# A change to a kernel

A Trainium2 kernel in raw Bass. Each change is traced through the code before it is run; then its result is given, and at the end why.

## The inputs

From the reference program:

~~~python
kernel_name = 'mk_decoder_postln_d1_seqx_r4_eae3f8'
~~~

The reference program's inputs, by name, type and shape:

~~~text
x: float32 [64, 128, 256]
ctx_768: float32 [64, 128, 192]
L0_attn_time_decay: float32 [256]
L0_attn_time_first: float32 [256]
L0_attn_Wk: float32 [256, 256]
L0_attn_Wv: float32 [256, 256]
L0_attn_Wr: float32 [256, 256]
L0_attn_Wo: float32 [256, 256]
L0_attn_ln_gamma: float32 [256]
L0_attn_ln_beta: float32 [256]
L0_xattn_Wq: float32 [256, 512]
L0_xattn_Wk: float32 [192, 512]
L0_xattn_Wv: float32 [192, 512]
L0_xattn_Wout: float32 [512, 256]
L0_xattn_bout: float32 [256]
L0_ffn_group_centroids: float32 [8, 256]
L0_ffn_expert_centroids: float32 [32, 256]
L0_ffn_bias: float32 [32]
L0_ffn_wg: float32 [32, 256, 512]
L0_ffn_wu: float32 [32, 256, 512]
L0_ffn_wd: float32 [32, 512, 256]
L0_ffn_sg: float32 [256, 512]
L0_ffn_su: float32 [256, 512]
L0_ffn_sd: float32 [512, 256]
~~~

## The kernel

This version passes the check below. Parts that the changes do not touch are left out, as marked.

~~~python
from contextlib import ExitStack
import concourse.bass as bass
from concourse import mybir
F32 = mybir.dt.float32
F32R = mybir.dt.float32r
I32 = mybir.dt.int32
U32 = mybir.dt.uint32
ALU = mybir.AluOpType
ACT = mybir.ActivationFunctionType
AX = mybir.AxisListType
P = 128
B, T, D = 64, 128, 256
TG = 4
NG = B // TG
GW = TG * T
GX = TG * D
DC = D // P
CD, CC = 192, 96
HEADS, DH = 8, 64
INNER = HEADS * DH
IC = INNER // P
HID = 512
HC = HID // P
E, G, K = 32, 8, 4
# ... lines 25 to 28 left out
SETW = TI * RT
# ... lines 30 to 41 left out
def apart(eng, past):
    eng.sem_inc(past, 1)
ONE = 1
DMA = 16
def begin(eng, *counts, dma=()):
    for c in counts:
        eng.sem_inc(c, ONE)
    for c in dma:
        eng.sem_inc(c, DMA)
class Parts:
    def __init__(self, nc, ctx, tag):
        self.nc, self.ctx, self.tag = nc, ctx, tag
    def sb(self, name, shape, dt=F32):
        return self.ctx.enter_context(self.nc.sbuf_tensor(self.tag + name, shape, dt))
    def bank(self, name):
        return self.ctx.enter_context(self.nc.psum_tensor(self.tag + name, [P, 512], F32))
    def sem(self, name):
        return self.ctx.enter_context(self.nc.semaphore(self.tag + name))
def setup_stage(nc, k, dram):
    with ExitStack() as ctx:
# ... lines 62 to 72 left out
        with nc.Block() as block:
# ... lines 74 to 109 left out
            def _(dve):
# ... lines 111 to 113 left out
                dve.memset(k.wkv_in[:], 0.0).then_inc(table, 1)
                dve.wait_ge(table, 2)
                dve.wait_ge(sig, 2)
                for c in range(DC):
                    dve.tensor_scalar(k.decay[:, c, :], ones[:], k.td[:, c:c + 1], None, ALU.mult).then_inc(table, 1)
                    dve.wait_ge(table, 5 + 3 * c)
                    dve.tensor_tensor_scan(k.decay[:, c, :], k.decay[:, c, :], zero[:], 1.0, ALU.mult, ALU.add).then_inc(table, 1)
                    dve.wait_ge(table, 6 + 3 * c)
                    dve.memset(k.decay[:, c, T - 1:T], 0.0).then_inc(table, 1)
# ... lines 123 to 135 left out
            def _(pe):
                pe.wait_ge(ident, 1)
                pe.wait_ge(cent, 4)
                for c in range(DC):
# ... lines 140 to 145 stand in the diff
        w = {n: p.sb("w" + n, [P, DC, D]) for n in "kvro"}
        xn, xnt = p.sb("xn", [P, TG, D]), p.sb("xnt", [P, DC, GW])
        sr, kv = p.sb("sr", [P, DC, GW]), p.sb("kv", [P, DC, GW])
        kc = p.sb("kc", [P, DC, GW])
        run, y = p.sb("run", [P, DC, GW]), p.sb("y", [P, DC, GW])
# ... lines 151 to 158 left out
        w_in, x_in = p.sem("w_in"), p.sem("x_in")
        stat_rdy, mv_rdy, ve_rdy, rs_rdy, off_rdy = (p.sem(n) for n in ("stat", "mv", "ve", "rs", "off"))
        xn_rdy, t_done, xnt_rdy = p.sem("xn"), p.sem("t_done"), p.sem("xnt")
        kvr_done, kv_rdy, sr_rdy = p.sem("kvr"), p.sem("kv"), p.sem("sr")
        w_rdy, run_rdy, wkv_rdy, y_rdy = p.sem("w"), p.sem("run"), p.sem("wkv"), p.sem("y")
        o_done, h_rdy, stat2_rdy, mv2_rdy = p.sem("o_done"), p.sem("h"), p.sem("stat2"), p.sem("mv2")
# ... lines 165 to 175 left out
        with nc.Block() as block:
            @block.sync
            def _(sp):
                begin(sp, dma=(x_in, w_in,))
                sp.dma_start(grouped(rows(k.x, 0)), dram["x"].rearrange("b t d -> t b d")[:, 0:TG, :]).then_inc(x_in, 16)
                for n in "kvro":
                    sp.dma_start(w[n][:], dram["w" + n].rearrange("(c p) n -> p c n", p=P)).then_inc(w_in, 16)
                with sp.Fori(1, NG) as g:
# ... lines 184 to 189 stand in the diff
                def turn(g):
                    pe.wait_ge(xn_rdy, ONE + g + 1)
# ... lines 192 to 211 left out
                def mix(g, h):
                    if h == 0:
                        pe.wait_ge(y_rdy, ONE + DC * (g + 1))
                    if at_least(g, 1):
                        pe.wait_ge(h_rdy, ONE + 2 * (g - 1) + h + 1)
# ... lines 217 to 236 left out
            def _(act):
# ... lines 238 to 245 left out
                def turned(g):
# ... lines 247 to 385 left out
class Plan:
# ... lines 387 to 389 left out
        self.ones, self.upto, self.whole = (p.sb(n, [P, E]) for n in ("p_ones", "upto", "whole"))
# ... lines 391 to 399 left out
    def make(self, dve, bank):
        taken, n_items, more, ones = self.taken, self.n_items, self.more, self.ones
        upto, whole, item = self.upto, self.whole, self.item
# ... lines 403 to 416 left out
        for part in range(PARTS):
# ... lines 418 to 428 left out
            then(dve.tensor_copy(col_i[:, 2:3], upto[:, E - 1:E]))
            dve.tensor_scalar(col_i[:, 3:4], upto[:, E - 1:E], -1.0, None, ALU.add).then_inc(self.listed, 1)
# ... lines 431 to 436 left out
          .then_inc(self.plan_in, 16)
        sp.wait_ge(self.plan_in, 32)
# ... lines 439 to 451 stand in the diff
        ntop = [p.sb(f"ntop{i}", [P, HEADS]) for i in range(2)]
# ... lines 453 to 458 left out
        zero = p.sb("zero", [P, D])
        rxs, rxt = p.sb("rxs", [P, TG, D]), p.sb("rxt", [P, DC, GW])
# ... lines 461 to 471 left out
        pos, kept, posc = p.sb("pos", [P, TG, K]), p.sb("kept", [P, TG, K]), p.sb("posc", [P, TG, K])
# ... lines 473 to 475 left out
        zero_rdy, filled = p.sem("zero_rdy"), p.sem("filled")
        bank_a = [p.bank(f"a{i}") for i in range(2)]
# ... lines 478 to 485 stand in the diff
        v_done, ot_rdy, o_done, h_rdy = p.sem("v_done"), p.sem("ot"), p.sem("o_done"), p.sem("h")
        xb_rdy, stat_rdy, mv_rdy, ve_rdy = p.sem("xb"), p.sem("stat"), p.sem("mv"), p.sem("ve")
        rs_rdy, x2_rdy, x2_out, xs_rdy = p.sem("rs"), p.sem("x2"), p.sem("x2_out"), p.sem("xs")
        rxs_rdy, nms_rdy, nrm_rdy, ex_rdy = p.sem("rxs"), p.sem("nms"), p.sem("nrm"), p.sem("ex")
        step, mask_rdy, slot_rdy, dif_rdy = p.sem("step"), p.sem("mask"), p.sem("slot"), p.sem("dif")
        posc_rdy, hand_rdy, scattered, tok_rdy = p.sem("posc"), p.sem("hand"), p.sem("scattered"), p.sem("tok")
        COUNTED = K + TG
        blank_rdy, blanked, half_rdy = p.sem("blank_rdy"), p.sem("blanked"), p.sem("half_rdy")
# ... lines 494 to 500 left out
        def held(h, kind):
            if not isinstance(h, int):
                return True
            return {"rt": 2 <= h < NG + 2, "rs": 2 <= h < NG + 2, "rp": 3 <= h < NG + 3}.get(kind, h < NG)
# ... lines 505 to 509 left out
        def before(h, i):
            if isinstance(h, int):
                return sum(bank == i for n in range(h) for _, _, bank in whole(n))
            return h * FULL[i] - (3 * FULL[i] - before(3, i))
        def upto(h, kind, m):
# ... lines 515 to 521 stand in the diff
            def two(i):
                for par in (1, 0):
# ... lines 524 to 533 left out
        def is_last(g, b):
            return isinstance(g, int) and g == NG - 1 and b == TG - 1
# ... lines 536 to 548 stand in the diff
                sp.wait_ge(zero_rdy, 1)
                def store(g):
                    sp.dma_start(k.out_d[bass.ds(g * FILLED, FILLED), :].rearrange("(p n) d -> p n d", p=P),
                                 zero[:, None, :].to_broadcast([P, FILLED // P, D])).then_inc(filled, 16)
                    sp.wait_ge(x2_rdy, ONE + g + 1)
                    sp.dma_start(k.x2_d[bass.ds(g * GW, GW), :].rearrange("(b t) d -> t b d", b=TG),
                                 grouped(rows(k.x, g))).then_inc(x2_out, 16)
# ... lines 556 to 565 stand in the diff
                with sp.Fori(2, (NG - 2) // 2) as i:
                    turnover(i)
# ... lines 568 to 570 left out
                sp.wait_ge(x2_out, DMA + 16 * NG)
                sp.wait_ge(filled, DMA + 16 * NG)
                sp.wait_ge(blanked, DMA + 16)
            @block.tensor
            def _(pe):
                begin(pe, *a_done, s_done, t_done, v_done, o_done)
                def fill(g, par, b, f):
                    for kind, m, i in jobs(g, b, f):
                        out = bank_a[i]
                        pe.wait_ge(a_out[i], ONE + before(g, i) + upto(g, kind, m) - 1)
                        if kind == "t":
                            pe.wait_ge(xs_rdy, ONE + g + 1)
                            for j in range(TG):
                                last = pe.transpose(out[:, j * P:(j + 1) * P], xs[:, j, m * P:(m + 1) * P], k.ident[:])
                        elif kind == "q":
# ... lines 586 to 604 stand in the diff
                                last = pe.transpose(out[:, j * P:(j + 1) * P], rxs[:, j, m * P:(m + 1) * P], k.ident[:])
                        elif kind == "rs":
                            pe.wait_ge(a_out[0], ONE + before(g, 0) + upto(g, "rt", 0))
                            pe.wait_ge(a_out[1], ONE + before(g, 1) + upto(g, "rt", 1))
                            for j in range(TG):
                                for c in range(DC):
                                    last = pe.matmul(out[:, j * (G + E):(j + 1) * (G + E)], rxt[:, c, j * T:(j + 1) * T],
                                                     k.cent[:, c, :], start=(c == 0), stop=(c == DC - 1))
                        else:
                            pe.wait_ge(mask_rdy, ONE + COUNTED * (g - 3 + 1))
                            pe.matmul(out[:, 0:TG * E], k.before[:], mask[:].rearrange("p t e -> p (t e)"),
# ... lines 616 to 618 left out
                        last.then_inc(a_done[i], 1)
                def scores(g, par, b):
                    s = g * TG + b
                    if b == 0:
                        pe.wait_ge(a_out[0], ONE + before(g, 0) + upto(g, "k", 2))
                        pe.wait_ge(a_out[1], ONE + before(g, 1) + upto(g, "k", 3))
                    pe.wait_ge(e_rdy, ONE + s)
# ... lines 626 to 632 left out
                def turned(s, b):
# ... lines 634 to 639 left out
                def out_rows(s):
                    pe.wait_ge(ot_rdy, ONE + s + 1)
                    pe.wait_ge(h_rdy, ONE + s)
# ... lines 643 to 645 left out
                def weigh(g, par, b):
                    s = g * TG + b
                    if b == 0:
                        pe.wait_ge(a_out[0], ONE + before(g, 0) + upto(g, "v", 2))
                        pe.wait_ge(a_out[1], ONE + before(g, 1) + upto(g, "v", 3))
                    pe.wait_ge(t_out, ONE + 2 * s + 2)
                    pe.wait_ge(ot_rdy, ONE + s)
                    for m in range(IC):
                        for r in range(2):
                            h = 2 * m + r
                            last = pe.matmul(bank_v[r * DH:(r + 1) * DH, m * T:(m + 1) * T],
                                             vv[par][:, b, h * DH:(h + 1) * DH], prob_t[:, r * IC + m, :],
                                             start=True, stop=True)
                    last.then_inc(v_done, 1)
                def slot(g, par, b):
# ... lines 661 to 664 left out
                    turned(s, b)
                    if not isinstance(s, int) or s:
                        out_rows(s - 1)
# ... lines 668 to 675 stand in the diff
                scores(0, 0, 0)
                groups(pe, slot)
                out_rows(B - 1)
                for h in (NG + 1, NG + 2):
                    for b in range(TG):
                        for f in range(3):
                            fill(h, 0, b, f)
# ... lines 683 to 695 stand in the diff
                    act.wait_ge(dif_rdy, ONE + r + 1)
                    act.activation(ex[:], dif[:], ACT.Exp).then_inc(ex_rdy, 1)
                def weights(s, b):
                    act.wait_ge(nb_rdy, ONE + s + 1)
                    if not isinstance(s, int) or s >= 2:
                        act.wait_ge(t_done, ONE + 2 * (s - 1))
                        act.wait_ge(rden_rdy, ONE + s - 1)
                    for r in range(2):
                        for m in range(IC):
                            h = r * IC + m
                            last = act.activation(prob[b % 2][:, h, :], bank_s[r][:, m * T:(m + 1) * T], ACT.Exp,
                                                  bias=ntop[b % 2][:, h:h + 1], accum_out=den[b % 2][:, h:h + 1])
                    last.then_inc(e_rdy, 1)
                def turned(s):
                    act.wait_ge(v_done, ONE + s)
                    for r in range(2):
                        act.wait_ge(t_done, ONE + 2 * s + r + 1)
                        act.activation(prob_t[:, r * IC:(r + 1) * IC, :],
                                       bank_t[r][:].rearrange("p (m t) -> p m t", m=IC), ACT.Copy).then_inc(t_out, 1)
                def normed(g):
                    act.wait_ge(nms_rdy, ONE + g + 1)
# ... lines 717 to 719 left out
                    last.then_inc(x2_rdy, 1)
                def slot(g, par, b):
                    s = g * TG + b
                    if b == 1 and (not isinstance(g, int) or g >= 2):
                        gate_exp(g - 2)
                    emptied(g + 1, 1 - par, b, 0)
# ... lines 726 to 739 stand in the diff
                for b in range(TG):
                    for f in range(3):
                        emptied(NG + 1, 0, b, f)
                gate_exp(NG - 1)
# ... lines 744 to 750 stand in the diff
                pool.wait_ge(half_rdy, 1)
                def stage(g):
# ... lines 753 to 758 stand in the diff
                    pool.tensor_scalar(ve[:], mv[:, :, 1], EPS, None, ALU.add).then_inc(ve_rdy, 1)
                    pool.tensor_scalar(nms[:], mv[:, :, 0], -1.0, None, ALU.mult).then_inc(ve_rdy, 1)
                    pool.tensor_scalar(dvar[:], mv[:, :, 1], float(D), None, ALU.mult).then_inc(ve_rdy, 1)
                    pool.wait_ge(ve_rdy, ONE + 3 * (g + 1))
                    if not first:
                        pool.wait_ge(x2_rdy, ONE + g)
                    pool.tensor_tensor(rs[:], ve[:], k.mhalf[:], ALU.pow).then_inc(rs_rdy, 1)
                    pool.wait_ge(rs_rdy, ONE + g + 1)
                    pool.tensor_tensor(off[:], nms[:], rs[:], ALU.mult).then_inc(nms_rdy, 1)
                def norms(g, first=False):
                    pool.tensor_tensor(dvr[:], dvar[:], rs[:], ALU.mult).then_inc(nrm_rdy, 1)
                    pool.wait_ge(nrm_rdy, ONE + 3 * g + 1)
                    pool.tensor_tensor(dvrr[:], dvr[:], rs[:], ALU.mult).then_inc(nrm_rdy, 1)
                    pool.wait_ge(nrm_rdy, ONE + 3 * g + 2)
                    if not first:
                        pool.wait_ge(step, ONE + STEPS * (g - 1) + INVERTED)
                    pool.tensor_tensor(nrm[:], dvrr[:], r_half[:], ALU.pow).then_inc(nrm_rdy, 1)
                    pool.wait_ge(x2_rdy, ONE + g + 1)
                    if not first:
                        for i in range(2):
                            pool.wait_ge(a_done[i], ONE + before(g + 1, i) + upto(g + 1, "rt", i))
                        apart(pool, k.past_pool)
                    pool.tensor_copy(rxs[:], grouped(rows(k.x, g))).then_inc(rxs_rdy, 1)
# ... lines 782 to 796 left out
                def scatter(r, batches, paced):
                    for j in batches:
                        if j == 0:
                            pool.wait_ge(slot_rdy, ONE + r + 1)
                            pool.wait_ge(tok_rdy, ONE + r)
                            pool.wait_ge(blanked, DMA + 16)
# ... lines 803 to 812 left out
                    if TG - 1 in batches:
                        pool.wait_ge(scattered, 16 * TG * K * (r + 1))
                        apart(pool, k.past_pool)
                        pool.tensor_scalar(k.tok[:], k.tok[:], float(GW), None, ALU.add).then_inc(tok_rdy, 1)
                def around(g):
                    after = not isinstance(g, int)
                    if after or g + 2 < NG:
                        for i in range(2):
                            pool.wait_ge(a_done[i], ONE + before(g + 1, i) + upto(g + 1, "t", i))
                        apart(pool, k.past_pool)
# ... lines 823 to 828 stand in the diff
                        counted(g - 2)
                    if after or g >= 1:
                        norms(g - 1, not after and g == 1)
                    if after or g >= 3:
                        scatter(g - 3, (3,), after or g < NG)
# ... lines 834 to 839 stand in the diff
                for g in range(4):
                    around(g)
# ... lines 842 to 846 left out
                scatter(NG - 2, (2, 3), False)
                counted(NG - 1)
# ... lines 849 to 854 stand in the diff
                    def __init__(self, r, done):
                        self.r, self.done = r, done
                    def __call__(self, ins):
# ... lines 858 to 860 left out
                def inverse_norms(r):
                    then = Steps(r, 0)
                    dve.wait_ge(nrm_rdy, ONE + 3 * (r + 1))
# ... lines 864 to 866 left out
                def choose_groups(r):
                    then = Steps(r, INVERTED)
                    h = r + 2
                    dve.wait_ge(a_out[0], ONE + before(h, 0) + upto(h, "rs", 0))
# ... lines 871 to 909 left out
                def place(r):
                    then = Steps(r, CHOSEN)
                    h = r + 3
                    dve.wait_ge(a_out[0], ONE + before(h, 0) + upto(h, "rp", 0))
                    then(dve.tensor_scalar(base[:], esel[:], float(ES), None, ALU.mult))
                    dve.wait_ge(ex_rdy, ONE + r + 1)
# ... lines 916 to 919 left out
                    then(dve.tensor_scalar(kept[:], pos[:], float(CAP), None, ALU.is_lt))
                    gates = k.gate[:, bass.ds(r * TG * K, TG * K)].rearrange("p (t q) -> p t q", t=TG)
                    dve.tensor_tensor(gates, dif[:], kept[:], ALU.mult)
                    then(dve.tensor_scalar(far[:], kept[:], -1.0, -float(FAR), ALU.add, ALU.mult))
                    then(dve.tensor_tensor(far[:], far[:], pos[:], ALU.add))
                    dve.wait_ge(tok_rdy, ONE + r)
                    dve.tensor_tensor(slot_i[:], far[:], base[:], ALU.add).then_inc(slot_rdy, 1)
                    dve.tensor_scalar(posc[:], pos[:], float(CAP - 1), None, ALU.min).then_inc(posc_rdy, 1)
                    dve.wait_ge(posc_rdy, ONE + r + 1)
# ... lines 929 to 936 stand in the diff
                            inverse_norms(g - 2)
                        dve.wait_ge(a_done[0], ONE + before(g, 0) + upto(g, kind, m))
                        bank = bank_a[0]
                        if kind == "rs":
                            done = dve.tensor_tensor(sc[:], bank[:, 0:TG * (G + E)].rearrange("p (t e) -> p t e", t=TG),
                                                     rn[:, :, None].to_broadcast([P, TG, G + E]), ALU.mult)
                        elif kind == "rp":
                            done = dve.tensor_tensor(hit[:], hot[:], bank[:, 0:TG * E]
                                                     .rearrange("p (t e) -> p t e", t=TG)[:, :, None, :]
                                                     .to_broadcast([P, TG, K, E]), ALU.mult)
# ... lines 947 to 953 stand in the diff
                    s = g * TG + b
                    dve.wait_ge(o_done, ONE + s + 1)
                    dve.wait_ge(xb_rdy, ONE + g + 1)
                    row = k.x[:, bass.ds(s * D, D)]
                    dve.tensor_tensor(row, bank_o[:, 0:D], row, ALU.add).then_inc(h_rdy, 1)
                    dve.wait_ge(h_rdy, ONE + s + 1)
                    apart(dve, k.past_dve)
                    dve.bn_stats(stat[:, b, :], row).then_inc(stat_rdy, 1)
                    dve.wait_ge(stat_rdy, ONE + s + 1)
                    if b == 0 and (not isinstance(g, int) or g):
                        dve.wait_ge(ve_rdy, ONE + 3 * g)
                    apart(dve, k.past_dve)
                    last = dve.bn_aggr(mv[:, b, :], stat[:, b, :])
                    if b == TG - 1:
                        last.then_inc(mv_rdy, 1)
                def largest(s, b):
# ... lines 970 to 974 left out
                    last.then_inc(nb_rdy, 1)
                def shares(s, b):
                    dve.wait_ge(e_rdy, ONE + s + 1)
                    dve.reciprocal(rden[:], den[b % 2][:]).then_inc(rden_rdy, 1)
                    dve.wait_ge(rden_rdy, ONE + s + 1)
                    for r in range(2):
                        part_ = prob[b % 2][:, r * IC:(r + 1) * IC, :]
                        dve.tensor_tensor(part_, part_, rden[:, r * IC:(r + 1) * IC, None].to_broadcast([P, IC, T]),
                                          ALU.mult).then_inc(n_rdy, 1)
                def slot(g, par, b):
# ... lines 985 to 989 left out
                    if not isinstance(s, int) or s:
                        finish(g - 1, TG - 1) if b == 0 else finish(g, b - 1)
                    emptied(g + 1, 1 - par, b, 1)
                    if b == 3 and (not isinstance(g, int) or g >= 1):
                        choose_groups(g - 1)
                    if b == 0 and (not isinstance(g, int) or g >= 2):
                        choose_experts(g - 2)
                    if b == 2 and (not isinstance(g, int) or g >= 2):
                        place(g - 2)
# ... lines 999 to 1004 stand in the diff
                largest(0, 0)
# ... lines 1006 to 1017 left out
def split_product(pe, out, chunks):
    last = None
    for n, ((lh, ll), (rh, rl)) in enumerate(chunks):
        for t, (a, b) in enumerate(((lh, rh), (lh, rl), (ll, rh))):
            last = pe.matmul(out, a, b, start=(n == 0 and t == 0), stop=(n == len(chunks) - 1 and t == 2))
    return last
def expert_stage(nc, k, dram):
    with ExitStack() as ctx:
# ... lines 1026 to 1029 left out
        wg = [[p.sb(f"wg{i}{h}", [P, DC, HID], F32R) for h in "hl"] for i in range(2)]
        wu = [[p.sb(f"wu{i}{h}", [P, DC, HID], F32R) for h in "hl"] for i in range(2)]
        wd = [[p.sb(f"wd{i}{h}", [P, HC, D], F32R) for h in "hl"] for i in range(2)]
        tok = [p.sb(f"tok{i}", [RT, TI], I32) for i in range(2)]
        xg = [p.sb(f"xg{i}", [RT, TI, D]) for i in range(2)]
        xt = [p.sb(f"xt{h}", [P, DC, SETW], F32R) for h in "hl"]
        sg = [p.sb(f"sg{i}", [P, SETW]) for i in range(2)]
        hid = [p.sb(f"hid{i}", [P, SETW]) for i in range(2)]
        ht = [[p.sb(f"ht{i}{h}", [P, HC, SETW], F32R) for h in "hl"] for i in range(2)]
# ... lines 1039 to 1045 left out
        t_done, xh_rdy, xl_rdy = p.sem("t_done"), p.sem("xh"), p.sem("xl")
        g_done, u_done, d_done = p.sem("g_done"), p.sem("u_done"), p.sem("d_done")
        sg_rdy, hid_rdy, hh_rdy, hl_rdy = p.sem("sg"), p.sem("hid"), p.sem("hh"), p.sem("hl")
        wh_rdy, wl_rdy, out_rdy = p.sem("wh"), p.sem("wl"), p.sem("out")
# ... lines 1050 to 1072 left out
        with nc.Block() as block:
# ... lines 1074 to 1166 left out
            def _(pe):
# ... lines 1168 to 1177 left out
                def up(w, a):
                    pe.wait_ge(xl_rdy, ONE + DC * (w + 1))
                    pe.wait_ge(wl_rdy, ONE + HC * (w + 1))
                    for m in range(HC):
                        job = HC * w + m
                        for wt, bank, used, done in ((wg, bank_g, sg_rdy, g_done), (wu, bank_u, hid_rdy, u_done)):
                            if at_least(job, 2):
                                pe.wait_ge(used, ONE + job - 1)
                            cols = slice(m * P, (m + 1) * P)
# ... lines 1187 to 1218 left out
            def _(act):
                begin(act, xh_rdy, sg_rdy, hh_rdy, wh_rdy, dh_rdy)
                def weights_high(w, par, i, m):
                    raw, high, c = PIECES[m]
                    if m in (0, 2):
                        act.wait_ge((g_in if m == 0 else u_in)[par], DMA + 16 * (i + 1))
                        if at_least(w, 2):
                            act.wait_ge(u_done, ONE + HC * (w - 1))
                    act.activation(high[par][0][:, c, :], raw[par][:, c, :], ACT.Copy).then_inc(wh_rdy, 1)
# ... lines 1228 to 1233 left out
                def turned(w):
# ... lines 1235 to 1268 left out
            def _(dve):
                begin(dve, xl_rdy, hid_rdy, hl_rdy, wl_rdy, out_rdy)
                dve.sem_inc(out_rdy, 2 * NP)
                def weights_low(w, par, m):
                    raw, parts, c = PIECES[m]
                    dve.wait_ge(wh_rdy, ONE + HC * w + m + 1)
                    dve.tensor_tensor(parts[par][1][:, c, :], raw[par][:, c, :], parts[par][0][:, c, :].bitcast(F32),
                                      ALU.subtract).then_inc(wl_rdy, 1)
                def turned(w):
# ... lines 1278 to 1320 left out
def combine_stage(nc, k, dram):
    with ExitStack() as ctx:
        p = Parts(nc, ctx, "f_")
        raw = [p.sb("raw_g", [P, DC, HID]), p.sb("raw_u", [P, DC, HID]), p.sb("raw_d", [P, HC, D])]
        wg, wu, wd = ([p.sb(f"w{n}{h}", raw[i].shape, F32R) for h in "hl"] for i, n in enumerate("gud"))
# ... lines 1326 to 1328 left out
        xs = [p.sb(f"xs{i}", [P, TG, D]) for i in range(2)]
        xt = [p.sb(f"xt{h}", [P, DC, GW], F32R) for h in "hl"]
        sg, hid = ([p.sb(f"{n}{i}", [P, GW]) for i in range(2)] for n in ("sg", "hid"))
        ht = [p.sb(f"ht{h}", [P, HC, GW], F32R) for h in "hl"]
# ... lines 1333 to 1338 left out
        w_in, idx_rdy = p.sem("w_in"), p.sem("idx")
        xs_in = [p.sem(f"xs_in{i}") for i in range(2)]
        row_in = [p.sem(f"row_in{i}") for i in range(2)]
        wh_rdy, wl_rdy, xl_rdy, hh_rdy, hl_rdy = (p.sem(n) for n in ("wh", "wl", "xl", "hh", "hl"))
        t_done, xh_rdy, g_done, u_done = p.sem("t_done"), p.sem("xh"), p.sem("g_done"), p.sem("u_done")
        sg_rdy, hid_rdy, d_done, sum_rdy = p.sem("sg"), p.sem("h"), p.sem("d_done"), p.sem("sum")
        add_rdy, stat_rdy, mv_rdy, ve_rdy = p.sem("add"), p.sem("stat"), p.sem("mv"), p.sem("ve")
        rs_rdy, res_rdy = p.sem("rs"), p.sem("res")
# ... lines 1347 to 1349 left out
        with nc.Block() as block:
# ... lines 1351 to 1404 left out
            def _(pe):
# ... lines 1406 to 1413 left out
                def up(g):
                    pe.wait_ge(xl_rdy, ONE + DC * (g + 1))
                    for m in range(HC):
                        job = HC * g + m
                        cols = slice(m * P, (m + 1) * P)
# ... lines 1419 to 1448 left out
            def _(act):
                begin(act, xh_rdy, sg_rdy, hh_rdy)
                act.sem_inc(sg_rdy, 1)
                def turned(g):
# ... lines 1453 to 1478 left out
            def _(dve):
# ... lines 1480 to 1483 left out
                def turned(g):
# ... lines 1485 to 1518 left out
                def group(g, a, i):
                    before = (g - 1, 1 - a, i if a else i - 1)
# ... lines 1521 to 1539 left out
                    for h in range(2):
                        dve.wait_ge(d_done, ONE + 2 * g + h + 1)
                        dve.tensor_tensor(res[a][:, 2 * h:2 * h + 2, :],
                                          bank_d[h][:].rearrange("p (t d) -> p t d", t=2),
                                          xs[a][:, 2 * h:2 * h + 2, :], ALU.add).then_inc(sum_rdy, 1)
                for i, w in enumerate((wg, wu, wd)):
                    dve.wait_ge(wh_rdy, i + 1)
                    dve.tensor_tensor(w[1][:], raw[i][:], w[0][:].bitcast(F32), ALU.subtract).then_inc(wl_rdy, 1)
# ... lines 1548 to 1561 left out
def build(nc, dram):
    with ExitStack() as ctx:
        def sb(name, shape, dt=F32):
            return ctx.enter_context(nc.sbuf_tensor(name, shape, dt))
        k = Kept()
# ... lines 1567 to 1574 stand in the diff
        k.gate, k.slot = sb("gate", [P, B * K]), sb("slot", [P, B * K], I32)
        k.past_dve, k.past_pool, k.past_sp = (ctx.enter_context(nc.semaphore(f"past_{n}")) for n in ("dve", "pool", "sp"))
        k.x2_d = nc.dram_tensor("x2_rows", [B * T, D], F32).ap()
        k.out_d = nc.dram_tensor("expert_rows", [SLOTS + SETW, D], F32).ap()
# ... lines 1579 to 1587 stand in the diff
_AS_THEY_ARE = {
    "x": "x", "td": "L0_attn_time_decay", "tf": "L0_attn_time_first", "gam": "L0_attn_ln_gamma",
    "bet": "L0_attn_ln_beta", "wq": "L0_xattn_Wq", "wxk": "L0_xattn_Wk", "wxv": "L0_xattn_Wv",
    "wout": "L0_xattn_Wout", "bout": "L0_xattn_bout", "gcen": "L0_ffn_group_centroids",
# ... lines 1592 to 1594 left out
_TRANSPOSED = {"wk": "L0_attn_Wk", "wv": "L0_attn_Wv", "wr": "L0_attn_Wr", "wo": "L0_attn_Wo"}
def kernel(**inputs):
# ... lines 1597 to 1604 left out
    dram = {n: nc.dram_tensor(f"in_{n}", a.shape, mybir.dt.from_np(a.dtype), kind="ExternalInput").ap()
            for n, a in arrays.items()}
    dram["out"] = nc.dram_tensor("out_rows", (B, T, D), F32, kind="ExternalOutput").ap()
# ... lines 1608 to 1610 left out
~~~

## The check

Each version is built for the chip and then run in the instruction-level simulator with its race detector on. The run must end, and the outputs must be finite and agree with the reference within bounds. A version can fail by a data race, a semaphore race, a deadlock, NaN or inf, wrong values, a read of memory that it has not written, or a refusal by the build. The simulator fills memory that was never written with NaN and refuses most reads of bytes that still belong to an earlier tile.

## Change 1, to the kernel above

~~~diff
--- before.py
+++ after.py
@@ -140,6 +140,11 @@
                     last = pe.transpose(tp[:, c * (G + E):(c + 1) * (G + E)], cen[:, c * P:(c + 1) * P],
                                         k.ident[0:G + E, 0:G + E])
                 last.then_inc(cen_t, 1)
+def load_context(sp, k, dram, g):
+    cols = bass.ds(g * GW, GW)
+    sp.dma_start(k.ctx_raw[:, 0, :], dram["ctx"][0:P, cols]).then_inc(k.c_in, 16)
+    for side in range(2):
+        sp.dma_start(k.ctx_raw[side * DH:(side + 1) * DH, 1, :], dram["ctx"][P:CD, cols]).then_inc(k.c_in, 16)
 def mixer_stage(nc, k, dram):
     with ExitStack() as ctx:
         p = Parts(nc, ctx, "m_")
@@ -184,6 +189,14 @@
                     sp.wait_ge(x_in, DMA + 16 * g)
                     sp.dma_start(grouped(rows(k.x, g)),
                                  dram["x"].rearrange("b t d -> t b d")[:, bass.ds(g * TG, TG), :]).then_inc(x_in, 16)
+                sp.dma_start(k.turned["q"][:, 0:DC, :], dram["wq"].rearrange("(c p) n -> p c n", p=P)).then_inc(k.wp_in, 16)
+                load_context(sp, k, dram, 0)
+                for n in "kv":
+                    sp.dma_start(k.turned[n][:, 0, :], dram["wx" + n][0:P, :]).then_inc(k.wp_in, 16)
+                    for side in range(2):
+                        sp.dma_start(k.turned[n][side * DH:(side + 1) * DH, 1, :], dram["wx" + n][P:CD, :])\
+                          .then_inc(k.wp_in, 16)
+                sp.dma_start(k.wo[:], dram["wout"].rearrange("(c p) n -> p c n", p=P)).then_inc(k.wp_in, 16)
             @block.tensor
             def _(pe):
                 begin(pe, t_done, kvr_done, o_done)
@@ -439,13 +452,13 @@
 def attention_stage(nc, k, dram):
     with ExitStack() as ctx:
         p = Parts(nc, ctx, "a_")
-        wq, wk, wv = p.sb("wq", [P, DC, INNER]), p.sb("wk", [CC, 2, INNER]), p.sb("wv", [CC, 2, INNER])
-        wo = p.sb("wo", [P, IC, D])
-        xs, xt = p.sb("xs", [P, TG, D]), p.sb("xt", [P, DC, GW])
-        ct = [p.sb(f"ct{i}", [CC, 2, GW]) for i in range(2)]
-        qt = [p.sb(f"qt{i}", [P, IC, GW]) for i in range(2)]
-        kt = [p.sb(f"kt{i}", [P, IC, GW]) for i in range(2)]
-        vv = [p.sb(f"vv{i}", [P, TG, INNER]) for i in range(2)]
+        wq = [p.sb(f"wq{h}", [P, DC, INNER], F32R) for h in "hl"]
+        wkv = {n: p.sb("w" + n, [P, 4, INNER], F32R) for n in "kv"}
+        wo = k.wo
+        xs = p.sb("xs", [P, TG, D])
+        xt = [p.sb(f"xt{h}", [P, DC, GW], F32R) for h in "hl"]
+        ct = p.sb("ct", [P, 3, GW], F32R)
+        qt, kt, vv = ([p.sb(n + "0", [P, IC, GW]), k.turned[t]] for n, t in (("qt", "q"), ("kt", "k"), ("vv", "v")))
         prob = [p.sb(f"prob{i}", [P, HEADS, T]) for i in range(2)]
         prob_t = p.sb("prob_t", [P, HEADS, T])
         ot = p.sb("ot", [P, IC, T])
@@ -478,8 +491,7 @@
         bank_s = [p.bank(f"s{i}") for i in range(2)]
         bank_t = [p.bank(f"t{i}") for i in range(2)]
         bank_v, bank_o = p.bank("v"), p.bank("o")
-        w_in, wo_in = p.sem("w_in"), p.sem("wo_in")
-        c_in = [p.sem(f"c_in{i}") for i in range(2)]
+        wh_rdy, wl_rdy, ch_rdy, cl_rdy, xh_rdy = (p.sem(n) for n in ("wh", "wl", "ch", "cl", "xh"))
         a_done, a_out = ([p.sem(f"{n}{i}") for i in range(2)] for n in ("a_done", "a_out"))
         s_done, nb_rdy, e_rdy = p.sem("s_done"), p.sem("nb"), p.sem("e")
         rden_rdy, n_rdy, t_done, t_out = p.sem("rden"), p.sem("n"), p.sem("t_done"), p.sem("t_out")
@@ -515,7 +527,10 @@
             job = next(x for x in whole(h) if x[:2] == (kind, m))
             same = [x for x in whole(h) if x[2] == job[2]]
             return same.index(job) + 1
-        ctx_d = dram["ctx"].rearrange("(c p) n -> p c n", p=CC)
+        def with_context(weights, cols, tokens):
+            return [(weights[:, 0, cols], ct[:, 0, tokens]), (weights[:, 0, cols], ct[:, 1, tokens]),
+                    (weights[:, 1, cols], ct[:, 0, tokens]), (weights[:, 2, cols], ct[:, 2, tokens]),
+                    (weights[0:DH, 3, cols], ct[0:DH, 2, tokens])]
         def groups(eng, slot):
             for b in range(TG):
                 slot(0, 0, b)
@@ -536,13 +551,9 @@
         with nc.Block() as block:
             @block.sync
             def _(sp):
-                begin(sp, dma=(w_in, wo_in, *c_in, x2_out, filled, blanked))
-                sp.dma_start(wq[:], dram["wq"].rearrange("(c p) n -> p c n", p=P)).then_inc(w_in, 16)
-                sp.dma_start(wk[:], dram["wxk"].rearrange("(c p) n -> p c n", p=CC)).then_inc(w_in, 16)
-                sp.dma_start(ct[0][:], ctx_d[:, :, 0:GW]).then_inc(c_in[0], 16)
-                sp.dma_start(wv[:], dram["wxv"].rearrange("(c p) n -> p c n", p=CC)).then_inc(w_in, 16)
-                sp.dma_start(wo[:], dram["wout"].rearrange("(c p) n -> p c n", p=P)).then_inc(wo_in, 16)
-                sp.dma_start(ct[1][:], ctx_d[:, :, GW:2 * GW]).then_inc(c_in[1], 16)
+                begin(sp, dma=(x2_out, filled, blanked))
+                sp.wait_ge(cl_rdy, ONE + 2)
+                load_context(sp, k, dram, 1)
                 FILLED = SLOTS // NG
                 sp.wait_ge(blank_rdy, 1)
                 sp.dma_start(k.slot_tok.rearrange("(p n) a -> p (n a)", p=RT), blank[:]).then_inc(blanked, 16)
@@ -556,10 +567,9 @@
                 def turnover(i):
                     for par in range(2):
                         g = 2 * i + par
-                        for n in range(2):
-                            sp.wait_ge(a_done[n], ONE + before(g + 1, n))
-                            apart(sp, k.past_sp)
-                        sp.dma_start(ct[par][:], ctx_d[:, :, bass.ds((g + 2) * GW, GW)]).then_inc(c_in[par], 16)
+                        sp.wait_ge(cl_rdy, ONE + 2 * (g + 2))
+                        apart(sp, k.past_sp)
+                        load_context(sp, k, dram, g + 2)
                         store(g)
                 turnover(0)
                 turnover(1)
@@ -586,19 +596,19 @@
                             if m == 0:
                                 pe.wait_ge(a_out[0], ONE + before(g, 0) + upto(g, "t", 0))
                                 pe.wait_ge(a_out[1], ONE + before(g, 1) + upto(g, "t", 1))
-                            for c in range(DC):
-                                last = pe.matmul(out[:], wq[:, c, m * P:(m + 1) * P], xt[:, c, :],
-                                                 start=(c == 0), stop=(c == DC - 1))
+                            cols = slice(m * P, (m + 1) * P)
+                            last = split_product(pe, out[:], [((wq[0][:, c, cols], wq[1][:, c, cols]),
+                                                               (xt[0][:, c, :], xt[1][:, c, :])) for c in range(DC)])
                         elif kind == "k":
                             if m == 0:
-                                pe.wait_ge(c_in[par], DMA + 8 * (g - par) + 16)
-                            for c in range(2):
-                                last = pe.matmul(out[:], wk[:, c, m * P:(m + 1) * P], ct[par][:, c, :],
-                                                 start=(c == 0), stop=(c == 1))
+                                pe.wait_ge(cl_rdy, ONE + 2 * (g + 1))
+                            five = with_context(wkv["k"], slice(m * P, (m + 1) * P), slice(0, GW))
+                            for n, (weight, token) in enumerate(five):
+                                last = pe.matmul(out[:], weight, token, start=(n == 0), stop=(n == 4))
                         elif kind == "v":
-                            for c in range(2):
-                                last = pe.matmul(out[:], ct[par][:, c, m * T:(m + 1) * T], wv[:, c, :],
-                                                 start=(c == 0), stop=(c == 1))
+                            five = with_context(wkv["v"], slice(0, INNER), slice(m * T, (m + 1) * T))
+                            for n, (weight, token) in enumerate(five):
+                                last = pe.matmul(out[:], token, weight, start=(n == 0), stop=(n == 4))
                         elif kind == "rt":
                             pe.wait_ge(rxs_rdy, ONE + g - 2 + 1)
                             for j in range(TG):
@@ -668,8 +678,8 @@
                     fill(g + 1, 1 - par, b, 1)
                     weigh(g, par, b)
                     fill(g + 1, 1 - par, b, 2)
-                pe.wait_ge(w_in, DMA + 48)
-                pe.wait_ge(wo_in, DMA + 16)
+                pe.wait_ge(k.wp_in, 8 * 16)
+                pe.wait_ge(wl_rdy, 6)
                 for b in range(TG):
                     for f in range(3):
                         fill(0, 0, b, f)
@@ -683,13 +693,30 @@
                 plan.totals(pe, bank_v)
             @block.scalar
             def _(act):
-                begin(act, e_rdy, t_out, ex_rdy, a_out[1], x2_rdy)
+                begin(act, e_rdy, t_out, ex_rdy, a_out[1], x2_rdy, ch_rdy, xh_rdy)
+                def weights_high(n):
+                    if n == "q":
+                        act.activation(wq[0][:], k.turned[n][:, 0:DC, :], ACT.Copy).then_inc(wh_rdy, 1)
+                        return
+                    for c in range(2):
+                        act.activation(wkv[n][:, 2 * c, :], k.turned[n][:, c, :], ACT.Copy).then_inc(wh_rdy, 1)
+                def context_high(g):
+                    act.wait_ge(k.c_in, 48 * (g + 1))
+                    if not isinstance(g, int) or g:
+                        act.wait_ge(a_done[0], ONE + before(g - 1, 0) + upto(g - 1, "v", 2))
+                        act.wait_ge(a_done[1], ONE + before(g - 1, 1) + upto(g - 1, "v", 3))
+                    for c in range(2):
+                        act.activation(ct[:, 2 * c, :], k.ctx_raw[:, c, :], ACT.Copy).then_inc(ch_rdy, 1)
                 def emptied(g, par, b, f):
                     for kind, m, i in jobs(g, b, f):
+                        if kind == "t":
+                            act.wait_ge(a_done[i], ONE + before(g, i) + upto(g, kind, m))
+                            act.activation(xt[0][:, m, :], bank_a[i][:], ACT.Copy).then_inc(xh_rdy, 1)
+                            continue
                         if i != 1:
                             continue
                         act.wait_ge(a_done[1], ONE + before(g, 1) + upto(g, kind, m))
-                        out = {"t": xt, "q": qt[par], "k": kt[par], "v": vv[par], "rt": rxt}[kind]
+                        out = {"q": qt[par], "k": kt[par], "v": vv[par], "rt": rxt}[kind]
                         act.activation(out[:, m, :], bank_a[1][:], ACT.Copy, scale=SCALE if kind == "q" else 1.0)\
                            .then_inc(a_out[1], 1)
                 def gate_exp(r):
@@ -726,14 +753,22 @@
                     turned(s)
                     if not is_last(g, b):
                         weights(s + 1, b + 1)
+                    if b == 0 and (not isinstance(g, int) or g + 1 < NG):
+                        context_high(g + 1)
                     emptied(g + 1, 1 - par, b, 1)
                     emptied(g + 1, 1 - par, b, 2)
                     if b == 0 and (not isinstance(g, int) or g):
                         normed(g - 1)
+                act.wait_ge(k.wp_in, 8 * 16)
+                weights_high("q")
+                context_high(0)
+                weights_high("k")
+                weights_high("v")
                 for b in range(TG):
                     for f in range(3):
                         emptied(0, 0, b, f)
                 weights(0, 0)
+                act.wait_ge(wl_rdy, 6)
                 groups(act, slot)
                 normed(NG - 1)
                 gate_exp(NG - 2)
@@ -744,7 +779,7 @@
             @block.gpsimd
             def _(pool):
                 pool.memset(zero[:], 0.0).then_inc(zero_rdy, 1)
-                begin(pool, xs_rdy, xb_rdy, ve_rdy, rs_rdy, rxs_rdy, nms_rdy, nrm_rdy, tok_rdy, mask_rdy)
+                begin(pool, xs_rdy, xb_rdy, cl_rdy, ve_rdy, rs_rdy, rxs_rdy, nms_rdy, nrm_rdy, tok_rdy, mask_rdy)
                 pool.memset(blank[:], 0).then_inc(blank_rdy, 1)
                 pool.memset(r_half[:], 0.5).then_inc(half_rdy, 1)
                 plan.numbers(pool)
@@ -753,6 +788,12 @@
                     pool.tensor_copy(xs[:], grouped(rows(k.x, g))).then_inc(xs_rdy, 1)
                     pool.tensor_tensor(grouped(rows(k.x, g)), grouped(rows(k.x, g)),
                                        k.bout[:, None, :].to_broadcast([P, TG, D]), ALU.add).then_inc(xb_rdy, 1)
+                def context_low(g):
+                    for c, side in ((0, slice(0, P)), (1, slice(DH, P))):
+                        pool.wait_ge(ch_rdy, ONE + 2 * g + c + 1)
+                        pool.tensor_tensor(ct[side, c + 1, :], k.ctx_raw[side, c, :], ct[side, 2 * c, :].bitcast(F32),
+                                           ALU.subtract).then_inc(cl_rdy, 1)
+                        pool.wait_ge(cl_rdy, ONE + 2 * g + c + 1)
                 def rstd(g, first=False):
                     pool.wait_ge(mv_rdy, ONE + g + 1)
                     apart(pool, k.past_pool)
@@ -823,6 +864,8 @@
                         stage(g + 2)
                     if after or g >= 1:
                         rstd(g - 1, not after and g == 1)
+                    if after or g + 1 < NG:
+                        context_low(g + 1)
                     if after or g >= 3:
                         scatter(g - 3, (2,), after or g < NG)
                     if after or g >= 2:
@@ -834,6 +877,7 @@
                     if after or g >= 2:
                         scatter(g - 2, (0, 1), after or g < NG)
                 stage(0)
+                context_low(0)
                 for i in range(2):
                     pool.wait_ge(a_done[i], ONE + 1)
                 stage(1)
@@ -849,6 +893,7 @@
                 scatter(NG - 1, range(TG), False)
             @block.vector
             def _(dve):
+                dve.wait_ge(k.wp_in, 8 * 16)
                 begin(dve, a_out[0], nb_rdy, rden_rdy, n_rdy, h_rdy, stat_rdy, mv_rdy, ot_rdy,
                       step, slot_rdy, posc_rdy, dif_rdy)
                 class Steps:
@@ -929,8 +974,22 @@
                     dve.tensor_tensor(k.slot[:, bass.ds(r * TG * K, TG * K)].rearrange("p (t q) -> p t q", t=TG),
                                       posc[:], base[:], ALU.add).then_inc(hand_rdy, 1)
                     assert then.done == STEPS, then.done
+                def weights_low():
+                    dve.wait_ge(wh_rdy, 1)
+                    dve.tensor_tensor(wq[1][:], k.turned["q"][:, 0:DC, :], wq[0][:].bitcast(F32), ALU.subtract)\
+                       .then_inc(wl_rdy, 2)
+                    for m, n in enumerate("kv"):
+                        for c, side in ((0, slice(0, P)), (1, slice(0, DH))):
+                            dve.wait_ge(wh_rdy, 2 + 2 * m + c)
+                            dve.tensor_tensor(wkv[n][side, 2 * c + 1, :], k.turned[n][side, c, :],
+                                              wkv[n][side, 2 * c, :].bitcast(F32), ALU.subtract).then_inc(wl_rdy, 1)
                 def emptied(g, par, b, f):
                     for kind, m, i in jobs(g, b, f):
+                        if kind == "t":
+                            dve.wait_ge(xh_rdy, ONE + DC * g + m + 1)
+                            dve.tensor_tensor(xt[1][:, m, :], bank_a[i][:], xt[0][:, m, :].bitcast(F32), ALU.subtract)\
+                               .then_inc(a_out[i], 1)
+                            continue
                         if i != 0:
                             continue
                         if kind == "rs":
@@ -947,7 +1006,7 @@
                         elif kind == "q":
                             done = dve.tensor_scalar(qt[par][:, m, :], bank[:], SCALE, None, ALU.mult)
                         else:
-                            out = {"t": xt, "k": kt[par], "v": vv[par], "rt": rxt}[kind]
+                            out = {"k": kt[par], "v": vv[par], "rt": rxt}[kind]
                             done = dve.tensor_copy(out[:, m, :], bank[:])
                         done.then_inc(a_out[0], 1)
                 def finish(g, b):
@@ -999,6 +1058,7 @@
                     dve.wait_ge(v_done, ONE + s + 1)
                     dve.tensor_copy(ot[:], bank_v[:].rearrange("p (m t) -> p m t", m=IC)).then_inc(ot_rdy, 1)
                     emptied(g + 1, 1 - par, b, 2)
+                weights_low()
                 for b in range(TG):
                     for f in range(3):
                         emptied(0, 0, b, f)
@@ -1567,8 +1627,6 @@
         k.ident, k.before, k.ones = sb("ident", [P, P]), sb("before", [P, P]), sb("ones", [P, P])
         k.mhalf = sb("mhalf", [P, TG])
         k.td, k.tf, k.gam, k.bet = (sb(n, [P, DC]) for n in ("td", "tf", "gam", "bet"))
-        k.decay, k.keep = sb("decay", [P, DC, T]), sb("keep", [P, GW])
-        k.wkv_in = sb("wkv_in", [P, DC, GW + 1])
         k.bout, k.ebias = sb("bout", [P, D]), sb("ebias", [P, E])
         k.cent, k.iota_e = sb("cent", [P, DC, G + E]), sb("iota_e", [P, E])
         k.tok, k.count = sb("tok", [P, TG], I32), sb("count", [P, E])
@@ -1579,9 +1637,18 @@
         k.plan = sb("plan", [1, 4 * P * PARTS], I32)
         k.plan_d = nc.dram_tensor("item_list", [P * PARTS, 4], I32).ap()
         k.slot_tok = nc.dram_tensor("slot_token", [SLOTS + SETW, 1], I32).ap()
-        setup_stage(nc, k, dram)
-        with nc.sbuf_tensor("x", [P, B * D], F32) as k.x:
-            mixer_stage(nc, k, dram)
+        with ExitStack() as early:
+            def kept(name, shape):
+                return early.enter_context(nc.sbuf_tensor(name, shape, F32))
+            k.x = kept("x", [P, B * D])
+            k.turned = {n: kept(n, [P, IC, GW]) for n in "qkv"}
+            k.wo, k.ctx_raw = kept("a_wo", [P, IC, D]), kept("ctx_raw", [P, 2, GW])
+            k.wp_in, k.c_in = (early.enter_context(nc.semaphore(n)) for n in ("wp_in", "c_in"))
+            with ExitStack() as mixing:
+                k.decay, k.keep, k.wkv_in = (mixing.enter_context(nc.sbuf_tensor(n, shape, F32)) for n, shape in (
+                    ("decay", [P, DC, T]), ("keep", [P, GW]), ("wkv_in", [P, DC, GW + 1])))
+                setup_stage(nc, k, dram)
+                mixer_stage(nc, k, dram)
             attention_stage(nc, k, dram)
         expert_stage(nc, k, dram)
         combine_stage(nc, k, dram)
~~~

### Trace

1. Hunks, in order.
 - `load_context`: three DMAs per group into `k.ctx_raw`, each adding 16 to `k.c_in`.
 - Mixer sync: eight DMAs on `k.wp_in` into `k.turned` and `k.wo`, plus context 0.
 - Attention buffers: F32R high/low `wq`, `wkv`, `xt`, `ct`; parity-1 `qt/kt/vv` alias `k.turned`.
 - Semaphores `w_in`, `wo_in`, `c_in[2]` go; `wh, wl, ch, cl, xh` come.
 - `with_context` replaces `ctx_d`.
 - Sync: context loads paced by `cl_rdy`.
 - PE: q, k and v become split products; prologue waits change.
 - ACT: `weights_high`, `context_high`, "t" on both banks.
 - Pool: `context_low`.
 - DVE: `weights_low`, "t" low parts with `a_out[i]`.
 - Build: `early` and `mixing` stacks.

2. Weight loads. q gives 1 DMA, k and v 3 each, `wo` 1: 8 in all, so 128. ACT, PE and DVE all wait `8 * 16`. `wp_in` gets no `begin`, and the waits add no DMA constant; they agree. The Trainium skill's DMA page says only the full count proves landing; every consumer waits for the full total, so DMAs sharing the semaphore do no harm. The DMAs may outlive the mixer block, but their targets and semaphores live in `early`. How the block's end treats an unfinished DMA is not printed.

3. Weight splits. `wh_rdy` has no begin: q gives 1, k gives 2 and 3, v gives 4 and 5. DVE waits 1, then `2 + 2 * m + c` = 2, 3, 4, 5. `wl_rdy` gets 2+1+1+1+1 = 6, matching the waits of PE and ACT. The second chunk of `k.turned[n]` is loaded at partitions 0-63 and 64-127, so the full-height ACT read finds written bytes. `wkv[n][64:128, 3]` stays unwritten; `with_context` reads only `weights[0:DH, 3, cols]`.

4. Is an aliased parity-1 buffer overwritten while raw weights are being read? First writes are `emptied(1, 1, ...)` in slot 0. ACT is held by `act.wait_ge(wl_rdy, 6)` before `groups`, so DVE has finished reading. DVE waited for `wh_rdy` 5 before its last subtract, so ACT has finished reading. Shapes: [P,4,512] matches `vv`'s old [P,TG,INNER]. That closes it.

5. Values of the context product. `ct[:,0]` is high of rows 0-127, `ct[:,1]` its low part. ACT fills all of `ct[:,2]` with high of rows 128-191, twice; Pool replaces partitions 64-127 with the low part. Five terms: wh·ch, wh·cl, wl·ch for chunk 0; `weights[:,2]`·`ct[:,2]` = wh·ch + wh·cl for chunk 1; and wl·ch on 64 partitions. Only wl·cl is absent, as in `split_product`. The v form swaps operands, [P,128] stationary and [P,512] moving. start at n 0, stop at n 4: one group, one bank. All outputs are 512 fp32 columns, one bank.

6. Operand legality. Pool's subtract reads and writes SBUF only. Its inputs and output start at the same partition, 0 or 64. DVE's xt subtract has one PSUM input and one SBUF input, within the PSUM page's limit. DVE's weight subtracts start both inputs at 0. F32R written by ACT and DVE already occurs in the expert stage's declarations; here Pool is an F32R writer too. The Trainium skill does not say it is barred.

7. Context pacing. Load 0: `c_in` 48, `context_high(0)` brings `ch_rdy` to 3, `context_low(0)` brings `cl_rdy` to 3. Sync waits `ONE + 2` = 3, then load 1, `c_in` 96. `turnover(0)`: g=0 waits 5, load 2; g=1 waits 7, load 3. Middle: g=6 waits 17 = context 7 low done, load 8. Last: i = 6, g=13 waits 31, load 15, `c_in` 768. Only one load is ever in flight, since `cl_rdy` follows ACT's full wait on the previous load. Thus neither a fill from a later load nor an overwrite of `ctx_raw` before its readers is possible.

8. Overwrite of `ct`. `context_high(g+1)` waits for group g's v 2 and v 3 on both banks. PE completes matmuls in program order by the TensorE page, so every earlier k and v read is finished. PE had waited `cl_rdy`, so Pool's earlier in-place write is finished too. PE's `ONE + 2 * (g + 1)` covers both lows and, through `ch_rdy`, both highs. The symbolic `before` is exact from h = 3; `weigh` already uses the same argument at slot g. The starting trip of `groups` is left out.

9. Two engines on `a_out[1]`. `begin` on ACT gives 1; DVE now adds for t 1, ACT for the other bank-1 jobs. Can these increments swap? PE fills a bank only after `a_out[i]` reaches `ONE + before + upto - 1`, and the next ACT increment waits on that fill's `a_done`. DVE's increment follows `xh_rdy`, hence ACT's `begin`. Each value has exactly one increment that can produce it. This orders the semaphore and also ACT's read, DVE's read and PE's next write of the bank.

10. `xt`. `xh_rdy` counts two per group; DVE waits `ONE + DC * g + m + 1`: 2 and 3 for g=0, 32 and 33 for g=15. PE at q 0 waits for both t releases, and each follows DVE's low and ACT's high. The old q readers are complete before `a_done` of the new t. Closed.

11. Deadlock search. Prologue: ACT needs only DMA; DVE needs ACT; PE needs `wl_rdy`; Pool's `context_low(0)` precedes its `a_done` wait and needs only ACT. Steady state: at slot g, b=0, ACT's `context_high(g+1)` needs load g+1, issued after context g low in the previous group and store g-2. Pool's `context_low(g+1)` follows `stage(g+2)` (t of g+1) and `rstd(g-1)`, whose `mv_rdy` comes from `finish(g-1, 3)` at b=0, after PE's `out_rows` there. PE waits for it only at k 0, after two t and four q jobs. The table behind `jobs` is left out; unless k 0 stood before `out_rows` in b=0, no cycle appears. Pool's `g + 1 < NG` and ACT's agree: context 15 is the last.

12. Space. `early`: 65536 + 24576 + 4096 + 4096 = 98304. Attention, printed: wq 8192, wkv 16384, xs 4096, xt 8192, ct 6144, parity-0 24576, prob 8192, prob_t 4096, ot 2048, zero 1024, rxs and rxt 8192 = 91136. Printed constants come to about 5.4 KiB. That is near 190 KiB of about 208; `k.plan` (2048 × PARTS) and hidden buffers follow. The total cannot be formed, and it is the main open risk. `decay`, `keep` and `wkv_in` are freed after the mixer, and no printed attention line uses them.

13. Weighing. No fault was met in the printed lines. The riskiest new access is the shared release of bank 1 by DVE and ACT, closed by `pe.wait_ge(a_out[i], ONE + before(g, i) + upto(g, kind, m) - 1)`. Next come the aliased raw weights, closed by `act.wait_ge(wl_rdy, 6)`. The remaining doubt is space and the unseen job table; the forecast is a pass.

Verdict before the run: it passes the check (chance of passing: 75 in 100).

### Result

The version failed with a data race.

~~~text
RaceCondition: Serialization hazard (Pool instruction with Q7 core 4 reading SBUF partitions 64-79 then Pool instruction with Q7 core 0 reading SBUF partitions 64-79): the earlier instruction completes at semaphore $183 >= 128 and engine Pool has only waited for $183 >= 0 when the current instruction issues; two Q7 cores both reading, or both writing, the same 16 SBUF partitions at the same time can corrupt data and hang the Pool engine (seen on trn2 hardware). Make the Pool engine wait for the earlier instruction's completion before it issues the current one.
Earlier instruction:
I-4027 :  PL DMACopy out=[dt.int32@slot_token_set:[[1, 41216], [1, 1]]] in=[dt.int32@tok_set+1:[[4, 128], [1, 1]], dt.int32@a_slot_i_set+7:[[16, 128], [1, 1]], R[Pool_val_40959_4025]] queue=qPoolDynamic mode=Copy oob_is_err=False cce_op=AluOpType.bypass single_packet=False ant_dge_precooked=False  update:S[a_scattered]+=16
Current instruction:
I-4047 :  PL TensorTensor wait:S[a_ch]>=11 out=[dt.float32r@a_ct_set+99328:[[1536, 64], [1, 512]]] in=[dt.float32@ctx_raw_set+66048:[[1024, 64], [1, 512]], dt.float32@a_ct_set+99328:[[1536, 64], [1, 512]]] op=AluOpType.subtract  update:S[a_cl]++1
~~~

## Trying a fix

The message names two Pool instructions. `I-4027` updates `a_scattered` and reads `a_slot_i_set+7`: likely batch 1, choice 3, the eighth scatter of round 0, complete at `$183 >= 128` = 8 * 16. `I-4047` waits `a_ch >= 11` = `ONE + 2 * 4 + 1 + 1`, so it is the `c` = 1 subtract of `context_low(4)`. `around(2)` ends with `scatter(0, (0, 1))`; `around(3)` then reaches the change's `context_low(g + 1)`. Its `slice(DH, P)` makes core 0 serve partitions 64-79, which core 4 serves for the scatter. The `cl_rdy` waits do not cover the scatters. The repair must wait for all scatters already issued: round g-3's first two batches and every earlier round. `around` knows that count. After `c` = 1 the existing `cl_rdy` wait protects the next scatter.

~~~diff
--- before.py
+++ after.py
@@ -866,4 +866,6 @@
                         rstd(g - 1, not after and g == 1)
                     if after or g + 1 < NG:
+                        if after or g >= 3:
+                            pool.wait_ge(scattered, 16 * TG * K * (g - 3) + 16 * K * 2)
                         context_low(g + 1)
                     if after or g >= 3:
~~~

At g = 3 the wait is 128, the very count in the message; each later g adds 256, matching one round of scatters. It equals everything issued so far, so no later DMA can fill it, and those scatters need nothing further from Pool. No buffer is added. The remaining risks are the left-out scatter lines, should they count otherwise, and a later fault that this one hid. Chance of passing: 80 in 100.

The patched version passed the check.

The run confirms that a completion wait on the issued scatters closes the race; the patched version was not run on a chip. It cures the fault and keeps the whole change. The wait also holds the `c` = 0 subtract, which starts at partition 0 and does not need it, so that overlap with the scatters is given up; by the message, which stops only at the `c` = 1 subtract, a wait just before that one should do, but that form was not run. The count per batch rests partly on left-out lines of `scatter`.

## Why change 1 failed

The deciding rule comes from the message: two Q7 cores may not both read, or both write, the same 16 SBUF partitions at once. A Pool compute instruction counts its cores from the operand's start partition, so a start at 64 shifts the cores, and program order on Pool does not end an earlier DMA.

Before the change the printed Pool compute operands started at partition 0, so each core stayed on its own 16 partitions.

A chip is exposed too: the hazard is real on trn2, with corruption or a Pool hang possible. This version on a chip: not run.

The trace in hindsight. Step 6 stopped short. Its sentence "Its inputs and output start at the same partition, 0 or 64" is true, but it treated matching starts as enough, without asking which Q7 core serves partition 64 when the operand starts there.

Step 11 listed `stage(g+2)` and `rstd(g-1)` before `context_low(g+1)` but not the scatter that ends the preceding `around`. The trace thus did not put the start-64 read beside an unfinished Pool DMA. Step 13 was wrong: it named the shared release of bank 1 the riskiest new access and forecast a pass, with the start-64 subtract absent from its doubts.

The printed wait on `scattered` stands under `if TG - 1 in batches`, so `scatter(g - 2, (0, 1), ...)` does not reach it. The wait after each subtract, `pool.wait_ge(cl_rdy, ONE + 2 * g + c + 1)`, hinted that a shifted start needs ordering on Pool.

Step 12's sums recount correctly (98304 and 91136 bytes), and space was not the failure: the patched version adds no buffer and passes.

To carry over. When a change adds or moves a Pool compute instruction, map its Q7 cores from each operand's start partition. Where a different core in an earlier Pool instruction reads the same 16 partitions that this one reads, or writes the same ones that it writes, check that Pool has waited for that earlier instruction's completion. The earlier instruction may be a Pool-issued scatter from a previous loop turn, which completes on its own semaphore. Check the Pool instructions that follow in the same way.
